# A change to a kernel

A Trainium2 kernel in raw Bass. Each change is traced through the code before it is run; then its result is given, and at the end why.

## The inputs

From the reference program:

~~~python
kernel_name = 'mk_macaron_d1_jaxref_r8_dc1da6'
~~~

The reference program's inputs, by name, type and shape:

~~~text
L0_attn_x: float32 [16, 256, 128]
L0_attn_Wq: float32 [128, 1024]
L0_attn_Wk: float32 [128, 1024]
L0_attn_Wv: float32 [128, 1024]
L0_attn_Wo: float32 [1024, 128]
L0_ffn_Wr: float32 [128, 8]
L0_ffn_br: float32 [8]
L0_ffn_W1: float32 [8, 128, 512]
L0_ffn_b1: float32 [8, 512]
L0_ffn_W2: float32 [8, 512, 128]
L0_ffn_b2: float32 [8, 128]
~~~

## The kernel

This version passes the check below. Parts that the changes do not touch are left out, as marked.

~~~python
from contextlib import ExitStack
import concourse.bass as bass
from concourse import mybir
F32 = mybir.dt.float32
F32R = mybir.dt.float32r
I32 = mybir.dt.int32
U32 = mybir.dt.uint32
ALU = mybir.AluOpType
ACT = mybir.ActivationFunctionType
AX = mybir.AxisListType
P = 128
BATCH, SEQ, D = 16, 256, 128
HEADS, HEAD = 16, 64
EXPERTS, DFF = 8, 512
TILES = BATCH * SEQ // P
QT = SEQ // P
PARTS = 2
PT = TILES // PARTS
NGP = PT + EXPERTS
NG = PARTS * NGP
# ... lines 21 to 24 left out
ROW = 4
RING = 4
C_ID, C_LOW, C_ONE = 0, P, 2 * P
C_ROPE = 3 * P
# ... lines 29 to 35 stand in the diff
    c = np.zeros((P, C_ALL), f)
    c[:, C_ID:C_ID + P] = np.eye(P, dtype=f)
    c[:, C_LOW:C_LOW + P] = np.triu(np.ones((P, P), f), 1)
    c[:, C_ONE:C_ONE + P] = 1
    pos = np.arange(SEQ, dtype=f)
    i = np.arange(HEAD // 2, dtype=f)
    cos, sin = [], []
    for s in (1.0, 4.0, 16.0):
        freq = f(1.0) / np.power(f(10000.0 * s), f(2.0) * i / f(HEAD), dtype=f)
        ang = pos[:, None] * freq[None, :]
        cos.append(np.cos(ang))
        sin.append(np.sin(ang))
    cos = np.mean(np.stack(cos), 0, dtype=f)
    sin = np.mean(np.stack(sin), 0, dtype=f)
    scale = f(HEAD) ** f(-0.5)
    for n, (a, b) in enumerate(((cos, cos), (sin, -sin))):
        t = np.concatenate([a, b], 1).reshape(QT, P, HEAD).transpose(1, 0, 2).reshape(P, QT * HEAD)
        at = C_ROPE + n * QT * HEAD
        c[:, at:at + QT * HEAD] = t * scale
        c[:, at + 2 * QT * HEAD:at + 3 * QT * HEAD] = t
# ... lines 56 to 66 stand in the diff
            return ctx.enter_context(nc.sbuf_tensor(name, shape, dt))
        def sem(name):
            return ctx.enter_context(nc.semaphore(name))
# ... lines 70 to 76 stand in the diff
        b1_col = sb("b1_col", [P, EXPERTS * FC])
# ... lines 78 to 84 stand in the diff
        w_lo = sb("w_lo", [P, 6, 512], F32R)
        Wo = sb("Wo", [P, HEADS // 2, D])
        stats = sb("stats", [P, TILES, 6])
        mv = sb("mv", [P, TILES, 2])
        ln = sb("ln", [P, 6, TILES])
        rstd = ln[:, 5, :]
# ... lines 91 to 114 stand in the diff
        V = sb("V", [P, 2, QT, 512])
        negmax = sb("negmax", [P, 2, QT])
        total = sb("total", [P, 2, QT])
        recip = sb("recip", [P, 2, QT])
        E = sb("E", [P, 4, QT, SEQ])
        W1_raw = (E[:, :, :, :].rearrange("p r t s -> p (r t s)"), V[:, :, :, :].rearrange("p h t s -> p (h t s)"))
        W1_HALF = EXPERTS * DFF // 2
        ET = sb("ET", [P, 2, QT * SEQ])
        OT = shared[:, :].rearrange("p (j s) -> p j s", j=HEADS // 2)
        ident = con[:, C_ID:C_ID + P]
        lower = con[:, C_LOW:C_LOW + P]
        ones_sq = con[:, C_ONE:C_ONE + P]
        def table(kind, which, tt):
            at = C_ROPE + ((2 * kind + which) * QT + tt) * HEAD
            return con[:, at:at + HEAD]
        x_in = [sem(f"x_in{n}") for n in range(4)]
        con_in = sem("con_in")
# ... lines 132 to 134 left out
        const_set = sem("const_set")
        zero_fill = sem("zero_fill")
# ... lines 137 to 140 left out
        w_lo_set = sem("w_lo_set")
# ... lines 142 to 152 left out
        def ffn_sems(n):
# ... lines 154 to 166 left out
            s.scattered = [sem(f"f{n}_scattered{k}") for k in range(PARTS)]
            s.xg_in = [sem(f"f{n}_xg_in{r}") for r in range(RING)]
            s.xt_mm = sem(f"f{n}_xt_mm")
# ... lines 170 to 173 left out
            s.ht_mm = sem(f"f{n}_ht_mm")
            s.ht_out = sem(f"f{n}_ht_out")
            s.y_mm = sem(f"f{n}_y_mm")
            s.y_out = sem(f"f{n}_y_out")
# ... lines 178 to 183 stand in the diff
        ln2_var = sem("ln2_var")
        ln2_sqrt = sem("ln2_sqrt")
        xn_set = sem("xn_set")
        xT_mm = sem("xT_mm")
# ... lines 188 to 193 left out
        turn_mm = sem("turn_mm")
# ... lines 195 to 204 left out
        pv_mm = sem("pv_mm")
        ot_set = sem("ot_set")
        wo_mm = sem("wo_mm")
        wo_added = sem("wo_added")
# ... lines 209 to 234 stand in the diff
                        store(part, q * RING + (r - behind), r)
            for j in range(NG - behind, NG):
                store(PARTS - 1, j, j % RING)
        def ffn_tensor(pe, s, n):
            for part in range(PARTS):
                if part == 0 and n == 1:
                    continue
                for g in range(part * PT // ROW, (part + 1) * PT // ROW):
                    turn_rows(pe, s, g)
                    if g == 0:
                        pe.wait_ge(small_in, 16 * 4)
                        pe.transpose(bank[5][:, 0:EXPERTS * FC], b1_rows[:, :],
                                     con[0:EXPERTS * FC, C_ID:C_ID + EXPERTS * FC]).then_inc(b1_turned, 1)
                    if g > part * PT // ROW:
                        logits(pe, s, g - 1)
                logits(pe, s, (part + 1) * PT // ROW - 1)
                rank(pe, s, part)
            def turn_x(j, r, q):
# ... lines 253 to 259 stand in the diff
            def expert(r):
                return pe.snap(experts[r % RING], min_val=0, max_val=EXPERTS - 1)
            def slot(q, r, w1=True, th=True, tx=True, w2=True, ahead=True):
                j, p = q * RING + r, r % 2
                if w1:
                    e = expert(r)
                    pe.wait_ge(s.xt_lo_out, j + 1)
                    if not (isinstance(j, int) and j < 2):
                        pe.wait_ge(s.h_out, j - 1)
                    for a, (xs, ws) in enumerate(((XT_hi, W1_hi), (XT_hi, W1_lo), (XT_lo, W1_hi))):
                        mm = pe.matmul(bank[1 + p][:, :], xs[:, p, :], ws[:, bass.ds(e * DFF, DFF)],
                                       start=(a == 0), stop=(a == 2))
                    mm.then_inc(s.h_mm, 1)
                    if ahead:
                        load_expert(q, r + 1)
                if th:
                    pe.wait_ge(s.h_out, j)
                    if not (isinstance(j, int) and j < 3):
                        pe.wait_ge(s.ht_out, j - 2)
                    for c in range(FC):
                        mm = pe.transpose(bank[3 + (1 - p)][:, c * P:(c + 1) * P],
                                          Hs[:, 1 - p, c * P:(c + 1) * P], ident)
                    mm.then_inc(s.ht_mm, 1)
                if tx:
                    turn_x(j + 2, (r + 2) % RING, q + (r + 2) // RING)
                if w2:
                    e2 = expert(r - 2)
                    pe.wait_ge(s.ht_out, j - 1)
                    if not (isinstance(j, int) and j < 4):
                        pe.wait_ge(s.y_out, j - 3)
                    for c in range(FC):
                        mm = pe.matmul(bank[5 + p][:, 0:D], HT[:, p, c, :],
                                       W2[:, bass.ds(e2 * (FC * D) + c * D, D)],
                                       start=(c == 0), stop=(c == FC - 1))
                    mm.then_inc(s.y_mm, 1)
            pe.wait_ge(s.routed, PARTS)
# ... lines 296 to 303 left out
            with pe.Fori(1, NG // RING - 1) as q:
                for r in range(RING):
                    slot(q, r)
            for r in range(RING):
                slot(NG // RING - 1, r, tx=r < 2, ahead=r < RING - 1)
            slot(NG // RING, 0, w1=False, tx=False)
            slot(NG // RING, 1, w1=False, th=False, tx=False)
        def turn_rows(pe, s, g):
            pe.wait_ge(s.normed, ROW * (g + 1))
# ... lines 313 to 319 stand in the diff
            cols = slice(part * PT * EXPERTS, (part + 1) * PT * EXPERTS)
            pe.matmul(bank[3][:, cols], lower, R[:, 3, cols], start=True, stop=True)
            pe.matmul(bank[4][:, cols], ones_sq, R[:, 3, cols], start=True, stop=True).then_inc(s.ranked, 1)
        def logits(pe, s, g):
            pe.wait_ge(s.turned_out, g + 1)
            for k in range(ROW):
                t = g * ROW + k
                mm = pe.matmul(bank[LOGIT_BANK][:, t * EXPERTS:(t + 1) * EXPERTS], XNT[:, g % 2, k * P:(k + 1) * P],
                               Wr[:, :], start=True, stop=True)
            mm.then_inc(s.logits, 1)
# ... lines 330 to 334 left out
        def turned_out(act, s, g):
# ... lines 336 to 338 left out
            act.activation(XNT[:, g % 2, :], bank[g % 2][:, :], ACT.Copy).then_inc(s.turned_out, 1)
        def ffn_scalar(act, s, n):
# ... lines 341 to 360 left out
            def copy_x(j, p):
                act.wait_ge(s.xt_mm, j + 1)
                if not (isinstance(j, int) and j < 2):
                    act.wait_ge(s.h_mm, j - 1)
                act.activation(XT_hi[:, p, :], bank[X_BANK[p]][:, 0:P], ACT.Copy).then_inc(s.xt_hi_out, 1)
            def slot(j, p, xt=True):
# ... lines 367 to 369 left out
                act.activation(Hs[:, p, :], bank[1 + p][:, :], ACT.Copy).then_inc(s.h_out, 1)
# ... lines 371 to 382 left out
            slot(NG - 3, 1)
            slot(NG - 2, 0, xt=False)
            slot(NG - 1, 1, xt=False)
        def norm_stats(dve, sl, s_var, s_sqrt, count):
            link(dve, dve.tensor_scalar(ln[:, 0, sl], mv[:, sl, 1], EPS, None, ALU.add))
# ... lines 388 to 393 left out
            link(dve, dve.reciprocal(rstd[:, sl], ln[:, 3, sl]))
        def row_stats(dve, part):
            for t in range(part * PT, (part + 1) * PT):
                if t % 8 == 0:
                    dve.wait_ge(x_in[t // 8], 16)
                ins = dve.bn_stats(stats[:, t, :], X[:, t, :])
            link(dve, ins)
        def aggregate(dve, tiles):
            for t in tiles:
                ins = dve.bn_aggr(mv[:, t, :], stats[:, t, :])
# ... lines 404 to 410 stand in the diff
            dve.wait_ge(w1_hi_set, 2)
            for k in range(2):
                cols = slice(k * W1_HALF, (k + 1) * W1_HALF)
                dve.tensor_tensor(W1_lo[:, cols], W1_raw[k], W1_hi[:, cols].bitcast(F32), ALU.subtract
                                  ).then_inc(w1_lo_set, 1)
        def ffn_vector(dve, s, n):
            if n == 0:
                for part in range(PARTS):
# ... lines 419 to 425 left out
            else:
                dve.wait_ge(wo_added, BATCH)
                for t in range(TILES - QT, TILES):
                    ins = dve.bn_stats(stats[:, t, :], X[:, t, :])
                link(dve, ins)
                aggregate(dve, range(TILES - QT, TILES))
# ... lines 432 to 436 left out
        def route(dve, s, n, part):
            if n == 0 and part == 0:
                dve.wait_ge(b1_turned, 1)
                dve.tensor_copy(b1_col[:, :], bank[5][:, 0:EXPERTS * FC]).then_inc(b1_set, 1)
                dve.wait_ge(b1_set, 1)
                dve.wait_ge(con_in, 16)
                dve.wait_ge(small_in, 16 * 4)
            def te(ap):
                return ap.rearrange("p (t e) -> p t e", e=EXPERTS)
            def et(ap):
                return ap.rearrange("p (e t) -> p e t", t=PT)
            def by_tile(v):
                return v.unsqueeze(2).to_broadcast([P, PT, EXPERTS])
            full = [P, PT, EXPERTS]
            desc = con[:, C_DESC:C_DESC + EXPERTS].unsqueeze(1).to_broadcast(full)
            sl = of_part(part)
            cols = slice(part * PT * EXPERTS, (part + 1) * PT * EXPERTS)
            lg, sh, cand, oh, ex, cnt, inc, exc = (R[:, k, cols] for k in range(8))
            mx, cm, se = (small[:, k, sl] for k in range(3))
            n_of, n_tiles, upto, before, adj = (small[:, k, part * PT:part * PT + EXPERTS] for k in range(3, 8))
            place_f, gate = small[:, 8, sl], small[:, 9, sl]
            dve.wait_ge(s.logits, (part + 1) * PT // ROW)
            link(dve, dve.tensor_tensor(te(lg), te(bank[LOGIT_BANK][:, cols]),
                                        br_all[:, :].unsqueeze(1).to_broadcast(full), ALU.add))
            link(dve, dve.tensor_reduce(mx, te(lg), AX.X, ALU.max))
            dve.tensor_tensor(te(sh), te(lg), by_tile(mx), ALU.subtract).then_inc(s.shifted, 1)
            link(dve, dve.tensor_tensor(te(cand), te(lg), by_tile(mx), ALU.is_equal))
            link(dve, dve.tensor_tensor(te(cand), te(cand), desc, ALU.mult))
            link(dve, dve.tensor_reduce(cm, te(cand), AX.X, ALU.max))
# ... lines 466 to 472 stand in the diff
            thr = con[:, C_THR:C_THR + PT].unsqueeze(1).to_broadcast([P, EXPERTS, PT])
            link(dve, dve.tensor_tensor(et(cand), n_of.unsqueeze(2).to_broadcast([P, EXPERTS, PT]), thr, ALU.is_gt))
            link(dve, dve.tensor_reduce(n_tiles, et(cand), AX.X, ALU.add))
            link(dve, dve.tensor_tensor_scan(upto, ones[:, 0:EXPERTS], n_tiles, 0.0, ALU.mult, ALU.add))
# ... lines 477 to 479 left out
            link(dve, dve.tensor_tensor(et(inc), et(exc), adj.unsqueeze(2).to_broadcast([P, EXPERTS, PT]), ALU.add))
            link(dve, dve.tensor_tensor(te(cand), te(bank[3][:, cols]),
                                        et(inc).rearrange("p e t -> p t e"), ALU.add))
            link(dve, dve.tensor_tensor(cand, cand, oh, ALU.mult))
            link(dve, dve.tensor_reduce(place_f, te(cand), AX.X, ALU.add))
            dve.tensor_copy(place[:, sl], place_f).then_inc(s.placed, 1)
            tiles = slice(part * NGP, (part + 1) * NGP)
            le = [P, NGP, EXPERTS - 1]
            link(dve, dve.tensor_tensor(first_le[:, part, :, :], upto[:, 0:EXPERTS - 1].unsqueeze(1).to_broadcast(le),
                                        con[:, C_TIX:C_TIX + NGP].unsqueeze(2).to_broadcast(le), ALU.is_le))
            link(dve, dve.tensor_reduce(expert_f[:, tiles], first_le[:, part, :, :], AX.X, ALU.add))
            dve.tensor_copy(expert_of[:, tiles], expert_f[:, tiles]).then_inc(s.routed, 1)
            dve.wait_ge(s.exped, part + 1)
            link(dve, dve.tensor_reduce(se, te(ex), AX.X, ALU.add))
            link(dve, dve.reciprocal(gate, se))
# ... lines 495 to 501 stand in the diff
            dve.wait_ge(s.routed, PARTS)
            experts = [dve.alloc_register(f"dve_f{n}_expert{r}") for r in range(RING)]
            def load_expert(q, r):
                dve.reg_load(experts[r % RING], expert_of[0:1, bass.ds(q * RING + r, 1)])
            def expert(r):
                return dve.snap(experts[r % RING], min_val=0, max_val=EXPERTS - 1)
            def relu(q, r, ahead=True):
# ... lines 509 to 511 left out
                if not (isinstance(j, int) and j < 2):
                    dve.wait_ge(s.y_mm, j - 1)
                for c in range(FC):
                    ins = dve.tensor_scalar(HT[:, p, c, :], bank[3 + p][:, c * P:(c + 1) * P],
                                            b1_col[:, bass.ds(e * FC + c, 1)], 0.0, ALU.add, ALU.max)
# ... lines 517 to 532 stand in the diff
            load_expert(0, 0)
            for j in range(3):
                x_lo(j, j)
            for j in range(RING):
                relu(0, j)
                x_lo(j + 3, j + 3)
                if j >= 1:
# ... lines 540 to 579 stand in the diff
                pool.wait_ge(w_hi_set, 1)
# ... lines 581 to 598 stand in the diff
        FIRST_QK_BANK = (4, 5, 6)
        ACT_PROBS = (0, 8, 10)
        REST_AT = 1 + PT // 4
        V_AT = ((4, 5), (6, 7))
        PROB_LAG, TURN_LAG, PV_LAG = 2, 3, 4
        def behind(b, h, lag):
            return (b - 1, h - lag + HEADS) if h < lag else (b, h - lag)
        def pe_turn_x(pe, b, first=False):
# ... lines 607 to 609 left out
            for t in range(QT):
                mm = pe.transpose(bank[TX_BANK][:, t * P:(t + 1) * P], xn[:, t, :], ident)
            mm.then_inc(xT_mm, 1)
        def pe_project(pe, tau, half, m):
            kind, t = m // QT, m % QT
            bk = m % 2
            n = tau if isinstance(tau, int) else tau[0]
            if m == 0:
                pe.wait_ge(xT_lo_set, (tau - half) // 2 + 1 if isinstance(tau, int) else tau[1] + 1)
# ... lines 619 to 625 left out
            for a, (xs, ws) in enumerate(((xT_hi, w_hi), (xT_hi, w_lo), (xT_lo, w_hi))):
                mm = pe.matmul(bank[bk][:, :], xs[:, t * P:(t + 1) * P], ws[:, 2 * kind + half, :],
                               start=(a == 0), stop=(a == 2))
            mm.then_inc(proj_mm, 1)
        def pe_turn_qk(pe, n, half, j, wo_before=None, at=QK_BANK):
# ... lines 631 to 636 left out
            for kind in range(2):
                for t in range(QT):
                    mm = pe.transpose(bank[at][:, (kind * QT + t) * P:(kind * QT + t + 1) * P],
                                      rot[:, kind, t, j * P:(j + 1) * P], ident)
            mm.then_inc(turn_mm, 1)
        def pe_scores(pe, b, h, first=False):
# ... lines 643 to 650 left out
            for t in range(QT):
                for a, (x1, x2) in enumerate(((0, 0), (0, 1), (1, 0))):
                    mm = pe.matmul(bank[2 + h % 2][:, t * SEQ:(t + 1) * SEQ], q[x1][:, t * P:(t + 1) * P], k[x2],
                                   start=(a == 0), stop=(a == 2))
            mm.then_inc(score_mm, 1)
        def pe_turn_e(pe, b, h, first=False):
# ... lines 657 to 663 left out
            for kt in range(QT):
                for t in range(QT):
                    mm = pe.transpose(bank[4 + h % 2][:, kt * SEQ + t * P:kt * SEQ + (t + 1) * P],
                                      E[:, h % 4, t, kt * P:(kt + 1) * P], ident)
            mm.then_inc(et_mm, 1)
        def pe_pv(pe, b, h, first=False):
# ... lines 670 to 676 left out
            for kt in range(QT):
                mm = pe.matmul(bank[7][at:at + HEAD, 0:SEQ], V[:, half, kt, i * HEAD:(i + 1) * HEAD],
                               ET[:, h % 2, kt * SEQ:(kt + 1) * SEQ], start=(kt == 0), stop=(kt == QT - 1))
            mm.then_inc(pv_mm, 1)
        def pe_wo(pe, b, b_prev, last=False):
# ... lines 682 to 684 left out
            for t in range(QT):
                for j in range(HEADS // 2):
                    mm = pe.matmul(bank[LAST_WO_BANK if last else WO_BANK][:, t * D:(t + 1) * D], OT[:, j, t * P:(t + 1) * P], Wo[:, j, :],
                                   start=(j == 0), stop=(j == HEADS // 2 - 1))
            mm.then_inc(wo_mm, 1)
        def pe_batch(pe, b, first=False, last=False):
            for half in range(2):
# ... lines 692 to 695 left out
                for i in range(HALF):
# ... lines 697 to 710 left out
                    if last and half == 1 and i >= HALF - PT // ROW:
                        g = i - (HALF - PT // ROW)
                        if g == 0:
                            pe.wait_ge(v_set, 2 * 2 * BATCH)
                            pe.wait_ge(qk_lo_set, 4 * 2 * BATCH)
# ... lines 716 to 720 left out
        def attention_tensor(pe):
            pe.wait_ge(w_lo_set, 1)
# ... lines 723 to 739 left out
        def act_hi(act, n, half, j, at=QK_BANK):
            act.wait_ge(turn_mm, 4 * n + j + 1)
            act.activation(qk_hi[:, half, j, :, :], bank[at][:, :].rearrange("p (k s) -> p k s", k=2),
                           ACT.Copy).then_inc(qk_hi_set, 1)
        def act_v(act, n, half, t):
            act.wait_ge(proj_mm, 6 * n + 5 + t)
            act.activation(V[:, half, t, :], bank[t % 2][:, :], ACT.Copy).then_inc(v_set, 1)
        def act_x_hi(act, b):
            act.wait_ge(xT_mm, b + 1)
            act.activation(xT_hi[:, :], bank[TX_BANK][:, 0:SEQ], ACT.Copy).then_inc(xT_hi_set, 1)
        def act_ot(act, b, j, first=False):
# ... lines 751 to 753 left out
            act.activation(OT[:, j, :], bank[7][:, 0:SEQ], ACT.Copy).then_inc(ot_set, 1)
        def act_et(act, b, h, first=False):
# ... lines 756 to 758 left out
            act.activation(ET[:, h % 2, :], bank[4 + h % 2][:, :], ACT.Copy).then_inc(et_set, 1)
        def act_exp(act, b, h, first=False):
# ... lines 761 to 772 left out
        def act_batch(act, b, first=False, last=False):
# ... lines 774 to 822 left out
        def dve_xn(dve, b, first=False):
# ... lines 824 to 835 left out
        def dve_rope(dve, n, half, m, first=False):
# ... lines 837 to 845 left out
            dve.tensor_tensor(rot_w[:, pb, :].rearrange("p (h j d) -> p h j d", j=2, h=HALF)[:, :, ::-1, :],
                              src.rearrange("p (h j d) -> p h j d", j=2, h=HALF),
                              table(kind, 1, t).rearrange("p (j d) -> p j d", j=2).unsqueeze(1)
                              .to_broadcast([P, HALF, 2, HEAD // 2]), ALU.mult).then_inc(rope_w, 1)
        def dve_lo(dve, n, half, j, at=QK_BANK):
# ... lines 851 to 853 left out
        def dve_max(dve, b, h):
            dve.wait_ge(score_mm, HEADS * b + h + 1)
            dve.tensor_reduce(negmax[:, h % 2, :], bank[2 + h % 2][:, :].rearrange("p (t s) -> p t s", t=QT),
                              AX.X, ALU.max, negate=True).then_inc(max_set, 1)
# ... lines 858 to 866 left out
        def dve_wo(dve, b, last=False):
# ... lines 868 to 871 left out
        def dve_measure(dve, b):
            dve.wait_ge(wo_added, b + 1)
            for t in range(QT):
                row = bass.ds(b * QT + t, 1)
                dve.bn_stats(stats[:, row, :].squeeze(1), X[:, row, :].squeeze(1)).then_inc(ffn[1].measured, 1)
        def dve_batch(dve, b, first=False, last=False, rest=False):
            for half in range(2):
# ... lines 879 to 881 left out
                for i in range(HALF):
# ... lines 883 to 887 left out
                    if not (first and h < PROB_LAG):
                        dve_prob(dve, *behind(b, h, PROB_LAG))
# ... lines 890 to 894 left out
                    if half == 0 and i == 4 and not last:
# ... lines 896 to 898 left out
                    if half == 0 and i == 6 and not last:
                        dve_x_lo(dve, b + 1)
                    if half == 0 and i == 7 and not first:
                        dve_measure(dve, b - 1)
                    if last and half == 1 and i == 1:
# ... lines 904 to 911 stand in the diff
                        t = PT + (b - 1) * 4 + (i - 4)
                        add_back(dve, ffn[0], t)
                        dve.wait_ge(ffn[0].added, t + 1)
                        dve.bn_stats(stats[:, bass.ds(t, 1), :].squeeze(1),
                                     X[:, bass.ds(t, 1), :].squeeze(1)).then_inc(ffn[0].measured, 1)
        def attention_vector(dve):
# ... lines 918 to 924 left out
            for g in range(PT // ROW, TILES // ROW):
                dve.wait_ge(ffn[0].gathered[g], 16 * ROW)
            with dve.Fori(1, REST_AT) as b:
                dve_batch(dve, b, rest=True)
            dve.wait_ge(ffn[0].measured, TILES)
            aggregate(dve, range(PT - RING, TILES))
            norm_stats(dve, slice(PT - RING, TILES), ln2_var, ln2_sqrt, 2)
            with dve.Fori(REST_AT, BATCH - 1) as b:
                dve_batch(dve, b)
            dve_batch(dve, BATCH - 1, last=True)
            for h in range(HEADS - PROB_LAG, HEADS):
                dve_prob(dve, BATCH - 1, h)
            dve.wait_ge(ffn[1].measured, TILES - QT)
            route(dve, ffn[1], 1, 0)
            aggregate(dve, range(PT, TILES - QT))
            dve_wo(dve, BATCH - 1, last=True)
            dve.wait_ge(wo_added, BATCH)
        def pool_rot(pool, n, m):
            pool.wait_ge(rope_w, 4 * n + m + 1)
            if m == 0 and not (isinstance(n, int) and n == 0):
                pool.wait_ge(turn_mm, 4 * n)
# ... lines 946 to 952 stand in the diff
            for n in range(1, 3):
                for m in range(4):
                    pool_rot(pool, n, m)
                for t in range(PT + (n - 1) * PT // 2, PT + n * PT // 2):
                    gather(pool, ffn[0], t)
# ... lines 958 to 963 stand in the diff
                             w1[k * EXPERTS // 2:(k + 1) * EXPERTS // 2].rearrange("e p f -> p e f")).then_inc(w1_in, 16)
        @block.sync
        def _(sp):
            sp.dma_start(con[:, :], consts).then_inc(con_in, 16)
            for g in range(4):
                sp.dma_start(X[:, 8 * g:8 * g + 8, :], x_t[:, 8 * g:8 * g + 8, :]).then_inc(x_in[g], 16)
            sp.dma_start(Wr[:, :], wr).then_inc(small_in, 16)
            sp.dma_start(br_all[:, :], br.rearrange("(a e) -> a e", a=1).to_broadcast([P, EXPERTS])).then_inc(small_in, 16)
            sp.dma_start(b1_rows[:, :], b1.rearrange("e (c p) -> (e c) p", p=P)).then_inc(small_in, 16)
            sp.dma_start(b2_all[:, :], b2.rearrange("(a e) d -> a (e d)", a=1).to_broadcast([P, EXPERTS * D])
# ... lines 974 to 981 stand in the diff
            for k, w in enumerate((wq, wk, wv)):
# ... lines 983 to 992 stand in the diff
            sp.wait_ge(out_done, 16 * (TILES // ROW))
        @block.tensor
        def _(pe):
            pe.wait_ge(con_in, 16)
            ffn_tensor(pe, ffn[0], 0)
            attention_tensor(pe)
            ffn_tensor(pe, ffn[1], 1)
        @block.scalar
        def _(act):
            ffn_scalar(act, ffn[0], 0)
            attention_scalar(act)
# ... lines 1004 to 1017 stand in the diff
            ffn_gpsimd(pool, ffn[0], 0)
            attention_gpsimd(pool)
            ffn_gpsimd(pool, ffn[1], 1)
def even_odd(w):
    return w.reshape(D, HEADS, HEAD // 2, 2).transpose(0, 1, 3, 2).reshape(D, HEADS * HEAD)
def kernel(L0_attn_x, L0_attn_Wq, L0_attn_Wk, L0_attn_Wv, L0_attn_Wo, L0_ffn_Wr, L0_ffn_br, L0_ffn_W1, L0_ffn_b1,
           L0_ffn_W2, L0_ffn_b2):
    import numpy as np
    import concourse.bacc as bacc
    from concourse.bass_utils import run_bass_kernel_spmd
    arrays = {
        "x": np.asarray(L0_attn_x), "wq": even_odd(np.asarray(L0_attn_Wq)), "wk": even_odd(np.asarray(L0_attn_Wk)),
        "wv": np.asarray(L0_attn_Wv), "wo": np.asarray(L0_attn_Wo), "wr": np.asarray(L0_ffn_Wr),
        "br": np.asarray(L0_ffn_br), "w1": np.asarray(L0_ffn_W1), "b1": np.asarray(L0_ffn_b1),
        "w2": np.asarray(L0_ffn_W2), "b2": np.asarray(L0_ffn_b2), "consts": constants(),
    }
    arrays = {f"in_{name}": np.ascontiguousarray(a) for name, a in arrays.items()}
    nc = bacc.Bacc("TRN2", target_bir_lowering=False, num_devices=1)
    args = [nc.dram_tensor(name, a.shape, mybir.dt.from_np(a.dtype), kind="ExternalInput").ap()
            for name, a in arrays.items()]
    out = nc.dram_tensor("out_0", (BATCH, SEQ, D), F32, kind="ExternalOutput").ap()
# ... lines 1039 to 1041 left out
~~~

## The check

Each version is built for the chip and then run in the instruction-level simulator with its race detector on. The run must end, and the outputs must be finite and agree with the reference within bounds. A version can fail by a data race, a semaphore race, a deadlock, NaN or inf, wrong values, a read of memory that it has not written, or a refusal by the build. The simulator fills memory that was never written with NaN and refuses most reads of bytes that still belong to an earlier tile. The race detector takes semaphore waits and drains, with what follows from them, as order. Queue order serves between TensorE's matmuls and transposes, except in the row-tile case below; on another engine it does not order a compute instruction's write after an earlier compute instruction's read, whatever the distance. It also counts as data races, when nothing orders them, two engines on one PSUM bank and 32-partition quadrant, reads included; two matmuls from different row tiles of one tiling mode into one bank and quadrant; and two Pool instructions in which different Q7 cores both read or both write the same 16 partitions, the cores being counted from each operand's start partition. A wait on an engine's compute instruction covers its earlier compute instructions. Most reads of SBUF or PSUM bytes last written under another tensor's name are refused, padding included.

## Change 1, to the kernel above

~~~diff
--- before.py
+++ after.py
@@ -29,7 +29,8 @@
 C_DESC = C_ROPE + 4 * QT * HEAD
 C_THR = C_DESC + EXPERTS
 C_TIX = C_THR + PT
-C_ALL = C_TIX + NGP
+C_TOKEN = C_TIX + NGP
+C_ALL = C_TOKEN + PT + NGP
 def constants():
     import numpy as np
     f = np.float32
@@ -56,11 +57,14 @@
     c[:, C_DESC:C_DESC + EXPERTS] = np.arange(EXPERTS, 0, -1)
     c[:, C_THR:C_THR + PT] = P * np.arange(PT)
     c[:, C_TIX:C_TIX + NGP] = np.arange(NGP)
+    c[:, C_TOKEN:C_TOKEN + PT + NGP] = P * np.arange(PT + NGP)[None, :] + np.arange(P)[:, None]
     return c
 def macaron_kernel(nc, x, wq, wk, wv, wo, wr, br, w1, b1, w2, b2, consts, out):
     x_t = x.rearrange("b (n p) d -> p (b n) d", p=P)
     out_t = out.rearrange("b (n p) d -> p (b n) d", p=P)
-    grouped_x = [nc.dram_tensor(f"grouped_x{k}", [NGP * P, D], F32).ap() for k in range(PARTS)]
+    WIDTH = (D, D + 1)
+    grouped_x = [nc.dram_tensor(f"grouped_x{k}", [NGP * P, WIDTH[k]], F32).ap() for k in range(PARTS)]
+    results = nc.dram_tensor("results", [(PT + NGP) * P, D], F32).ap()
     grouped_y = [nc.dram_tensor(f"grouped_y{k}", [NGP * P, D], F32).ap() for k in range(PARTS)]
     with ExitStack() as ctx:
         def sb(name, shape, dt=F32):
@@ -70,7 +74,7 @@
         bank = [ctx.enter_context(nc.psum_tensor(f"bank{n}", [P, 512], F32)) for n in range(8)]
         con = sb("con", [P, C_ALL])
         X = sb("X", [P, TILES, D])
-        XN = sb("XN", [P, TILES, D])
+        XN = sb("XN", [P, TILES, D + 1])
         W1_hi = sb("W1_hi", [P, EXPERTS * DFF], F32R)
         W2 = sb("W2", [P, EXPERTS * FC * D])
         b1_rows = sb("b1_rows", [EXPERTS * FC, P])
@@ -78,7 +82,7 @@
         b2_all = sb("b2_all", [P, EXPERTS * D])
         Wr = sb("Wr", [P, EXPERTS])
         br_all = sb("br_all", [P, EXPERTS])
-        zero = sb("zero", [P, D])
+        blank = sb("blank", [P, D + 1])
         ones = sb("ones", [P, PT * EXPERTS])
         w_raw = sb("w_raw", [P, 6, 512])
         w_hi = sb("w_hi", [P, 6, 512], F32R)
@@ -91,24 +95,26 @@
         XNT = sb("XNT", [P, 2, ROW * P])
         R = sb("R", [P, 8, TILES * EXPERTS])
         small = sb("small", [P, 12, TILES])
-        first_le = sb("first_le", [P, PARTS, NGP, EXPERTS - 1])
         expert_f = sb("expert_f", [P, NG])
         expert_of = sb("expert_of", [P, NG], I32)
         place = sb("place", [P, TILES], U32)
         half_gate = sb("half_gate", [P, TILES])
-        XG = sb("XG", [P, RING, D])
+        XG = sb("XG", [P, RING, D + 1])
+        token = sb("token", [P, NGP + 1], U32)
         XT_hi = sb("XT_hi", [P, 2, P], F32R)
         XT_lo = sb("XT_lo", [P, 2, P], F32R)
         shared = sb("shared", [P, 4 * DFF])
         Hs = shared[:, 0:2 * DFF].rearrange("p (r f) -> p r f", r=2)
         HT = shared[:, 2 * DFF:4 * DFF].rearrange("p (r c t) -> p r c t", r=2, c=FC)
         Y = sb("Y", [P, RING, D])
+        first_le = Y[:, :, :].rearrange("p r d -> p (r d)")[:, 0:PARTS * NGP * (EXPERTS - 1)].rearrange(
+            "p (k n e) -> p k n e", k=PARTS, e=EXPERTS - 1)
         xn = sb("xn", [P, QT, D])
         xT_hi = sb("xT_hi", [P, SEQ], F32R)
         xT_lo = sb("xT_lo", [P, SEQ], F32R)
         rot_u = sb("rot_u", [P, 2, 512])
         rot_w = sb("rot_w", [P, 2, 512])
-        rot = XN[:, 0:2 * QT * 4, :].rearrange("p (k t c) d -> p k t (c d)", k=2, t=QT)
+        rot = w_raw[:, 0:2 * QT, :].rearrange("p (k t) c -> p k t c", k=2)
         qk_hi = sb("qk_hi", [P, 2, PAIRS, 2, SEQ], F32R)
         qk_lo = sb("qk_lo", [P, 2, PAIRS, 2, SEQ], F32R)
         W1_lo = qk_hi[:, :, :, :, :].rearrange("p h j k s -> p (h j k s)")
@@ -178,6 +184,8 @@
             s.y_stored = [sem(f"f{n}_y_stored{r}") for r in range(RING)]
             s.gathered = [sem(f"f{n}_gathered{r}") for r in range(TILES // ROW)]
             s.added = sem(f"f{n}_added")
+            s.token_set = sem(f"f{n}_token_set")
+            s.y_sent = [sem(f"f{n}_y_sent{r}") for r in range(RING)]
             s.measured = sem(f"f{n}_measured")
             return s
         ffn = [ffn_sems(0), ffn_sems(1)]
@@ -209,26 +217,27 @@
         attn_done = wo_added
         block = ctx.enter_context(nc.Block())
         LOGIT_BANK, X_BANK = 6, (0, 7)
-        def ffn_load_store(sp, s):
+        def ffn_load_store(sp, s, n):
             def load(part, j, r, free):
-                if free is not None:
+                if n == 1 and part == 1 and not (isinstance(j, int) and j < NGP + RING - 1):
+                    sp.wait_ge(s.token_set, free - (NGP - 1))
+                elif free is not None:
                     sp.wait_ge(s.xt_mm, free)
-                sp.dma_start(XG[:, r, :], grouped_x[part][bass.ds((j - part * NGP) * P, P), :]).then_inc(s.xg_in[r], 16)
+                sp.dma_start(XG[:, r, 0:WIDTH[part]], grouped_x[part][bass.ds((j - part * NGP) * P, P), :]
+                             ).then_inc(s.xg_in[r], 16)
             def store(part, j, r):
+                if n == 1 and part == 1:
+                    return
                 sp.wait_ge(s.y_out, j + 1)
                 sp.dma_start(grouped_y[part][bass.ds((j - part * NGP) * P, P), :], Y[:, r, :]).then_inc(s.y_stored[r], 16)
             behind = 2 * RING
             for part in range(PARTS):
                 sp.wait_ge(s.scattered[part], 16 * PT)
+                for j in range(part * NGP, part * NGP + behind):
+                    load(part, j, j % RING, j - RING + 1 if j >= RING else None)
+                    if part == 1:
+                        store(0, j - behind, j % RING)
                 first = part * NGP // RING
-                if part == 0:
-                    for j in range(behind):
-                        load(0, j, j % RING, j - RING + 1 if j >= RING else None)
-                else:
-                    with sp.Fori(first, first + behind // RING) as q:
-                        for r in range(RING):
-                            load(part, q * RING + r, r, q * RING + (r - RING + 1))
-                            store(part - 1, q * RING + (r - behind), r)
                 with sp.Fori(first + behind // RING, first + NGP // RING) as q:
                     for r in range(RING):
                         load(part, q * RING + r, r, q * RING + (r - RING + 1))
@@ -253,7 +262,7 @@
                 pe.wait_ge(s.xg_in[r], (q + 1) * 16)
                 if not (isinstance(j, int) and j < 2):
                     pe.wait_ge(s.xt_lo_out, j - 1)
-                pe.transpose(bank[X_BANK[r % 2]][:, 0:P], XG[:, r, :], ident).then_inc(s.xt_mm, 1)
+                pe.transpose(bank[X_BANK[r % 2]][:, 0:P], XG[:, r, 0:D], ident).then_inc(s.xt_mm, 1)
             experts = [pe.alloc_register(f"f{n}_expert{r}") for r in range(RING)]
             def load_expert(q, r):
                 pe.reg_load(experts[r % RING], expert_of[0:1, bass.ds(q * RING + r, 1)])
@@ -313,7 +322,7 @@
             if g >= 2:
                 pe.wait_ge(s.turned_out, g - 1)
             for k in range(ROW):
-                mm = pe.transpose(bank[g % 2][:, k * P:(k + 1) * P], XN[:, g * ROW + k, :], ident)
+                mm = pe.transpose(bank[g % 2][:, k * P:(k + 1) * P], XN[:, g * ROW + k, 0:D], ident)
             mm.then_inc(s.turned, 1)
         def rank(pe, s, part):
             pe.wait_ge(s.onehot, part + 1)
@@ -404,7 +413,7 @@
             link(dve, ins)
         def normalise(dve, s, tiles):
             for t in tiles:
-                dve.tensor_scalar(XN[:, t, :], X[:, t, :], mv[:, t, 0:1], rstd[:, t:t + 1],
+                dve.tensor_scalar(XN[:, t, 0:D], X[:, t, :], mv[:, t, 0:1], rstd[:, t:t + 1],
                                   ALU.subtract, ALU.mult).then_inc(s.normed, 1)
         def split_w1(dve, n):
             dve.wait_ge(w1_in, 16 * 2 * (n + 1))
@@ -466,7 +475,7 @@
             dve.tensor_tensor(te(oh), te(cand), by_tile(cm), ALU.is_equal).then_inc(s.onehot, 1)
             dve.wait_ge(s.ranked, part + 1)
             link(dve, dve.tensor_copy(et(cnt), te(bank[4][:, cols]).rearrange("p t e -> p e t")))
-            dve.wait_ge(const_set, 2)
+            dve.wait_ge(const_set, 3)
             link(dve, dve.tensor_tensor_scan(inc, ones[:, :], cnt, 0.0, ALU.mult, ALU.add))
             link(dve, dve.tensor_tensor(exc, inc, cnt, ALU.subtract))
             link(dve, dve.tensor_reduce(n_of, et(cnt), AX.X, ALU.add))
@@ -495,7 +504,7 @@
             link(dve, dve.tensor_scalar(half_gate[:, sl], gate, 0.5, None, ALU.mult))
         def add_back(dve, s, t):
             row = slice(t, t + 1) if isinstance(t, int) else bass.ds(t, 1)
-            dve.scalar_tensor_tensor(out=X[:, row, :].squeeze(1), in0=XN[:, row, :].squeeze(1),
+            dve.scalar_tensor_tensor(out=X[:, row, :].squeeze(1), in0=XN[:, row, 0:D].squeeze(1),
                                      scalar=half_gate[:, row], in1=X[:, row, :].squeeze(1),
                                      op0=ALU.mult, op1=ALU.add).then_inc(s.added, 1)
         def multiply(dve, s, n):
@@ -517,16 +526,21 @@
                 ins.then_inc(s.ht_out, 1)
                 if ahead:
                     load_expert(q, r + 1)
-            def x_lo(j, r):
+            def x_lo(j, r, tokens=False):
                 dve.wait_ge(s.xt_hi_out, j + 1)
+                if tokens:
+                    dve.tensor_copy(token[:, bass.ds(j - (NGP - 1), 1)], XG[:, r % RING, D:D + 1]
+                                    ).then_inc(s.token_set, 1)
                 if not (isinstance(j, int) and j < 2):
                     dve.wait_ge(s.h_mm, j - 1)
                 dve.tensor_tensor(XT_lo[:, r % 2, :], bank[X_BANK[r % 2]][:, 0:P], XT_hi[:, r % 2, :].bitcast(F32),
                                   ALU.subtract).then_inc(s.xt_lo_out, 1)
-            def add_b2(j, r, stores):
+            def add_b2(j, r, stores, sent=False):
                 e = expert(r)
                 dve.wait_ge(s.y_mm, j + 1)
-                if stores is not None:
+                if sent:
+                    dve.wait_ge(s.y_sent[r], (stores - NGP // RING) * 16)
+                elif stores is not None:
                     dve.wait_ge(s.y_stored[r], stores * 16)
                 dve.tensor_tensor(Y[:, r, :], bank[5 + r % 2][:, 0:D], b2_all[:, bass.ds(e * D, D)],
                                   ALU.add).then_inc(s.y_out, 1)
@@ -540,40 +554,49 @@
                     add_b2(j - 1, j - 1, None)
             last = NG // RING - 1
             back = NG // RING - PT // RING
-            def turn(q, groups, end=False):
+            def turn(q, groups, end=False, tokens=False, sent=False):
                 for r in range(RING):
                     relu(q, r, ahead=not (end and r == RING - 1))
                     if not end or r + 3 < RING:
-                        x_lo(q * RING + (r + 3), r + 3)
+                        x_lo(q * RING + (r + 3), r + 3, tokens)
                     t = (q - back) * RING + r
                     if groups:
                         add_back(dve, s, t)
-                    add_b2(q * RING + (r - 1), (r - 1) % RING, q if r else q - 1)
+                    add_b2(q * RING + (r - 1), (r - 1) % RING, q if r else q - 1,
+                           sent=sent or (n == 1 and isinstance(q, int) and q == NGP // RING + 1 and r >= 1))
                     if groups:
                         if n == 0:
                             dve.wait_ge(s.added, t + 1)
                             dve.bn_stats(stats[:, bass.ds(t, 1), :].squeeze(1),
                                          X[:, bass.ds(t, 1), :].squeeze(1)).then_inc(s.measured, 1)
-            for first, end, groups in ((1, back, ()), (back, back + PT // RING // 2, (0, 1)),
-                                       (back + PT // RING // 2, last, (2, 3))):
+            half_back = back + PT // RING // 2
+            ranges = ((back, half_back, (0, 1)), (half_back, last, (2, 3)))
+            part_1 = NGP // RING
+            if n == 0:
+                ranges = ((1, back, ()),) + ranges
+            else:
+                ranges = ((1, part_1 - 1, ()), (part_1 - 1, part_1 + 1, ())) + ranges
+            for first, end, groups in ranges:
+                if n == 1 and first == back:
+                    for q in range(part_1 + 1, back):
+                        turn(q, (), tokens=True)
                 for g in groups:
                     dve.wait_ge(s.gathered[g], 16 * ROW)
                 with dve.Fori(first, end) as q:
-                    turn(q, groups)
+                    turn(q, groups, tokens=n == 1 and first >= part_1 - 1, sent=n == 1 and first >= back)
             if n == 0:
                 dve.wait_ge(s.measured, PT - RING)
                 aggregate(dve, range(PT - RING))
                 norm_stats(dve, slice(0, PT - RING), ln2_var, ln2_sqrt, 1)
-            turn(last, True, end=True)
-            add_b2(NG - 1, RING - 1, NG // RING - 1)
+            turn(last, True, end=True, tokens=n == 1, sent=n == 1)
+            add_b2(NG - 1, RING - 1, NG // RING - 1, sent=n == 1)
         def ffn_gpsimd(pool, s, n):
             for part in range(PARTS):
                 pool.wait_ge(s.placed, part + 1)
-                if n == 0 and part == 0:
-                    pool.wait_ge(zero_fill, 16 * PARTS)
+                pool.wait_ge(zero_fill, 16 * (PARTS if n == 0 else PARTS + 1))
                 for t in range(part * PT, (part + 1) * PT):
                     pool.indirect_dma_start(out=grouped_x[part], out_offset=bass.IndirectOffsetOnAxis(ap=place[:, t:t + 1], axis=0),
-                                            in_=XN[:, t, :], in_offset=None).then_inc(s.scattered[part], 16)
+                                            in_=XN[:, t, 0:WIDTH[part]], in_offset=None).then_inc(s.scattered[part], 16)
             if n == 0:
                 pool.wait_ge(attn_w_in, 16 * 7)
                 pool.tensor_copy(w_hi[:, :, :], w_raw[:, :, :]).then_inc(w_hi_set, 1)
@@ -581,18 +604,22 @@
                 pool.tensor_tensor(w_lo[:, :, :], w_raw[:, :, :], w_hi[:, :, :].bitcast(F32),
                                    ALU.subtract).then_inc(w_lo_set, 1)
             results_stored(pool, s, 0)
-            for t in range(PT):
+            for t in range(PT if n == 0 else ROW):
                 gather(pool, s, t)
             if n == 1:
-                results_stored(pool, s, 1)
-                for t in range(PT, TILES):
-                    gather(pool, s, t)
+                for k in range(NGP):
+                    pool.wait_ge(s.y_out, NGP + k + 1)
+                    pool.wait_ge(s.token_set, k + 2)
+                    pool.indirect_dma_start(out=results, out_offset=bass.IndirectOffsetOnAxis(ap=token[:, k + 1:k + 2], axis=0),
+                                            in_=Y[:, k % RING, :], in_offset=None).then_inc(s.y_sent[k % RING], 16)
+                    if ROW + k < PT:
+                        gather(pool, s, ROW + k)
         def results_stored(pool, s, part):
             for r in range(RING):
                 pool.wait_ge(s.y_stored[r], 16 * (part + 1) * (NGP // RING))
             pool.wait_ge(s.scattered[part], 16 * PT)
         def gather(pool, s, t):
-            pool.indirect_dma_start(out=XN[:, t, :], out_offset=None, in_=grouped_y[t // PT],
+            pool.indirect_dma_start(out=XN[:, t, 0:D], out_offset=None, in_=grouped_y[t // PT],
                                     in_offset=bass.IndirectOffsetOnAxis(ap=place[:, t:t + 1], axis=0)
                                     ).then_inc(s.gathered[t // ROW], 16)
         WO_BANK, LAST_WO_BANK, TX_BANK, QK_BANK = 6, 7, 0, 6
@@ -904,8 +931,6 @@
                         dve.wait_ge(ffn[1].measured, PT)
                         aggregate(dve, range(PT))
                         norm_stats(dve, of_part(0), ffn[1].var_ready, ffn[1].sqrt_ready, 1)
-                    if last and half == 1 and i == 2:
-                        dve.wait_ge(turn_mm, 4 * 2 * BATCH)
                     if last and half == 1 and 2 <= i < 2 + PT // ROW:
                         normalise(dve, ffn[1], range((i - 2) * ROW, (i - 1) * ROW))
                     if half == 1 and i >= 4 and rest:
@@ -946,7 +971,7 @@
             pool.tensor_tensor(rot[:, m // QT, m % QT, :], rot_u[:, m % 2, :], rot_w[:, m % 2, :],
                                ALU.add).then_inc(rot_set, 1)
         def attention_gpsimd(pool):
-            pool.wait_ge(ffn[0].added, PT)
+            pool.wait_ge(w_lo_set, 1)
             for m in range(4):
                 pool_rot(pool, 0, m)
             results_stored(pool, ffn[0], 1)
@@ -958,6 +983,9 @@
             with pool.Fori(3, 2 * BATCH) as n:
                 for m in range(4):
                     pool_rot(pool, n, m)
+        def blank_rows(sp, k):
+            sp.dma_start(grouped_x[k].rearrange("(n p) d -> p n d", p=P),
+                         blank[:, 0:WIDTH[k]].unsqueeze(1).to_broadcast([P, NGP, WIDTH[k]])).then_inc(zero_fill, 16)
         def load_w1(sp):
             for k in range(2):
                 sp.dma_start(W1_raw[k].rearrange("p (e f) -> p e f", e=EXPERTS // 2),
@@ -974,8 +1002,7 @@
                          ).then_inc(small_in, 16)
             sp.wait_ge(const_set, 1)
             for k in range(PARTS):
-                sp.dma_start(grouped_x[k].rearrange("(n p) d -> p n d", p=P),
-                             zero[:, :].unsqueeze(1).to_broadcast([P, NGP, D])).then_inc(zero_fill, 16)
+                blank_rows(sp, k)
             load_w1(sp)
             sp.dma_start(W2[:, :].rearrange("p (e c d) -> p e c d", e=EXPERTS, c=FC),
                          w2.rearrange("e (c p) d -> p e c d", p=P)).then_inc(ffn_w_in, 16)
@@ -983,10 +1010,18 @@
                 for half in range(2):
                     sp.dma_start(w_raw[:, 2 * k + half, :], w[:, 512 * half:512 * half + 512]).then_inc(attn_w_in, 16)
             sp.dma_start(Wo[:, :, :], wo.rearrange("(j p) d -> p j d", p=P)).then_inc(attn_w_in, 16)
-            ffn_load_store(sp, ffn[0])
+            ffn_load_store(sp, ffn[0], 0)
+            sp.dma_start(grouped_x[1].rearrange("(n p) d -> p n d", p=P)[:, :, D],
+                         con[:, C_TOKEN + PT:C_TOKEN + PT + NGP], allow_slow_non_contiguous=True).then_inc(zero_fill, 16)
             sp.wait_ge(pv_mm, HEADS * BATCH)
             load_w1(sp)
-            ffn_load_store(sp, ffn[1])
+            ffn_load_store(sp, ffn[1], 1)
+            for r in range(RING):
+                sp.wait_ge(ffn[1].y_sent[r], 16 * (NGP // RING))
+            for g in range(PT // ROW, TILES // ROW):
+                sp.dma_start(XN[:, ROW * g:ROW * g + ROW, 0:D],
+                             results[P * (ROW * g - PT):P * (ROW * g - PT + ROW), :].rearrange("(n p) d -> p n d", p=P)
+                             ).then_inc(ffn[1].gathered[g], 16)
             for g in range(TILES // ROW):
                 sp.wait_ge(ffn[1].added, ROW * (g + 1))
                 sp.dma_start(out_t[:, ROW * g:ROW * g + ROW, :], X[:, ROW * g:ROW * g + ROW, :]).then_inc(out_done, 16)
@@ -1004,14 +1039,16 @@
             ffn_scalar(act, ffn[1], 1)
         @block.vector
         def _(dve):
-            dve.memset(zero[:, :], 0.0).then_inc(const_set, 1)
+            dve.memset(blank[:, :], 0.0).then_inc(const_set, 1)
+            dve.wait_ge(con_in, 16)
+            dve.tensor_copy(XN[:, PT:TILES, D], con[:, C_TOKEN:C_TOKEN + PT]).then_inc(const_set, 1)
             dve.memset(ones[:, :], 1.0).then_inc(const_set, 1)
             ffn_vector(dve, ffn[0], 0)
             attention_vector(dve)
             ffn_vector(dve, ffn[1], 1)
             for t in range(PT, TILES):
                 if t % ROW == 0:
-                    dve.wait_ge(ffn[1].gathered[t // ROW], 16 * ROW)
+                    dve.wait_ge(ffn[1].gathered[t // ROW], 16)
                 add_back(dve, ffn[1], t)
         @block.gpsimd
         def _(pool):
~~~

### Trace

1. Hunks, with PT=16, NGP=24, NG=48, TILES=32, RING=ROW=4.
- `con` gains 40 columns at `C_TOKEN`, value `128*col + p`.
- `grouped_x[1]` is 129 wide; new DRAM `results`, 40*128 rows.
- `XN`, `XG` widen to 129; `zero` becomes `blank`; new `token` [P,25] U32.
- `first_le` becomes a view of `Y`; `rot` a view of `w_raw`.
- New semaphores `token_set`, `y_sent[r]`.
- SP: loads wait on `token_set` for n=1, part 1; those stores are dropped; the first 8 loads of part 1 are unrolled.
- PE transposes, `normalise`, `add_back`, `gather` slice `0:D`.
- `route` waits `const_set` 3.
- `x_lo` copies `XG[:, r, D]` to `token`; `add_b2` waits `y_sent`; DVE loop ranges split for n=1.
- Pool: `zero_fill` wait per part; scatter of `Y` to `results`.
- DVE wait `turn_mm` removed; Pool attention start waits `w_lo_set` instead of `added`.
- SP: `blank_rows`, a third `zero_fill` DMA into column D, readback of `results` into `XN`.
- DVE prologue writes `XN[:, 16:32, D]`; the tail waits `gathered` 16.

2. Space. `XN` adds 128 B, `XG` 16, `blank` 4, `token` 100, `con` 160; `first_le` frees 2*24*7*4 = 1344 B. The net is a decrease. The view needs 336 of the 512 columns of `Y`, which fits.

3. `const_set`. DVE increments for `blank` (1), the token copy (2), `ones` (3). SP waits 1, `route` waits 3. One engine increments, so each value has one meaning.

4. Token values. Real rows carry 0..2047 from `XN[:, PT:TILES, D]`; padding rows carry 2048..5119 from the third DMA. All lie under 5120 rows and are unique. Column D of `XN` tiles 16..31 is no longer overwritten, since `rot` moved and all writers slice `0:D`. Part 0 moves only `0:D`.

5. The third `zero_fill` DMA overwrites column D of `grouped_x[1]`. Is it ordered after the ffn0 loads that read that column? It carries no wait of its own but follows `ffn_load_store(sp, ffn[0], 0)`, whose last store waits `y_out >= 48`. That follows `y_mm`, the PE transposes and their `xg_in` waits for all 48 loads, and `scattered[1]` was waited on SP. Closed. Pool waits 32 in ffn0, before the third DMA can exist (it follows from Pool's scatters), and 48 in ffn1. Both are full counts.

6. Does x_lo for n=1 cover each token? Ranges: back = 12-4 = 8, half_back = 10, last = 11, part_1 = 6. They are Fori(1,5), Fori(5,7) with tokens, unrolled q=7, Fori(8,10), Fori(10,11), last turn. The first token copy is q=5, r=0: j=23, column 0, count 1. The last is q=11, r=0: j=47, column 24, count 25. After tile j the count is j-22. Pool for k waits `token_set >= k+2`, tile 24+k, and reads column k+1, the column of tile 24+k. Consistent.

7. Tile 23 is a part 0 tile, loaded `0:D` only. Its copy reads `XG[:, 3, D]`, last written under `XG` by ffn0's load of tile 47 (part 1, 129 wide), so the bytes are written. Column 0 is never read. Can load 27 overwrite slot 3 first? `j < NGP + RING - 1` is false for 27, so it waits `token_set >= 24-23 = 1`, exactly that copy. Loads 24..26 replace slots of tiles 20..22, which have no token copy, and wait `xt_mm`. Load j in general waits j-26, the copy of tile j-4, which follows `xt_hi_out >= j-3` and so the transpose. The same wait chain puts the load of tile j before its copy.

8. `Y` ring for n=1. `add_b2` of tile J in slot r must follow the reader of tile J-4. Up to J=27 (q=7, r=0, slot 3, stores 6) it waits `y_stored[3] >= 96`, store of tile 23. J=28 (q=7, r=1) has `sent`, waits `y_sent[0] >= 16`, k=0. J=31 (q=8, r=0) waits `y_sent[3] >= 16`, k=3. J=47 waits `y_sent[3] >= 80`, k=19, tile 43. Each send on a slot follows a `y_out` that followed the previous send's completion, so one send per semaphore is in flight.

9. Is there a cycle? SP issues load j then store j-8 for j=24..31. Load 31 needs the copy of tile 27 (q=6, r=0), before which DVE did `add_b2(22)`, needing store 18, issued after load 26. Store 23 needs `y_out >= 24`, same step of q=6. Pool gathers tile 4+k after send k. DVE before q=8 waits `gathered[0]`, `[1]`: tiles 4..7 need k=3, `y_out >= 28` (q=7, r=0) and token 27. Before q=10, tiles up to 15 need k=11, `y_out >= 36`; tile 35 is added at q=9, r=0. No cycle.

10. Readback. SP waits `y_sent[r] >= 96` for all r, then loads `results` rows 0..2047, all written by real tokens. It overwrites `XN` tiles 16..31, read earlier by the scatter (SP waited `scattered[1]`) and PE. One DMA per group matches the wait of 16.

11. `rot` in `w_raw`. Shape [P,2,2,512] as before. `pool.wait_ge(w_lo_set, 1)` orders the first write after Pool's last read of `w_raw`. `rot` and `XN` no longer overlap, so the removed `turn_mm` wait has no job for `rot`. The ffn0 gathers in attention target tiles 16..31 after `results_stored`.

12. `first_le` in `Y`. ffn0 route writes precede every `add_b2` behind `link` and `s.routed`. In ffn1, `route(dve, ffn[1], 1, 0)` writes columns 0..167 and part 1 writes 168..335, slots 0, 1 and part of 2. Those slots were last read by ffn0's SP stores of tiles 44..46. Does DVE follow their completion? `results_stored(pool, ffn[0], 1)` waits `y_stored[r] >= 192`, all 12 stores per slot. Pool then gathers tiles 16..31, and DVE waits `ffn[0].gathered[g]` 64 for g=4..7 in `attention_vector`, well before the route. Closed. Stores read `Y` under its own name after `add_b2` fills the slot.

13. Operands. The F32 to U32 `tensor_copy` has SBUF operands and exact values below 2^24. The column D DMA makes 24 element descriptors per partition, far below 65,535 per engine, the limit in the Trainium skill's "DMA: Bandwidth & Descriptors". Offsets such as `(stores - 6) * 16` and `j - 23` are nonnegative where used.

14. One more look at dropping `pool.wait_ge(ffn[0].added, PT)`: `pool_rot` still waits `rope_w`, and the readers of `rot` on PE lie in omitted lines that are unchanged. Lines 419 to 425 and 432 to 436 are left out as well.

15. No fault follows from the printed lines. The riskiest new access is load 27 overwriting `XG[:, 3, D]` against the tile 23 copy, closed by `sp.wait_ge(s.token_set, free - (NGP - 1))`; next is `first_le` over `Y`, closed by the `gathered` waits. The forecast is a pass, with a residual risk from the register-indexed accesses and a build refusal.

Verdict before the run: it passes the check (chance of passing: 77 in 100).

### Result

The version passed the check.

## Why change 1 passed

A near version failed with a data race:

~~~text
RaceCondition: Single-core race (core 0)
WRITE(results) without proper synchronization with prior op WRITE(results) that updates f1_y_sent2 to 16, but this WRITE only waited on f1_y_sent2 >= 0. Both are SDMA packets (numbered per (queue, engine) ring, over the whole run, in the order their producers registered them): prior is packet #104 on SWDGE queue 0 (qPoolDynamic) engine 15; current is packet #108 on SWDGE queue 0 (qPoolDynamic) engine 15: same ring (engine 15), but no packet from #104 up to (not including) #108 carries DMB or WB, and a bit on the later packet itself orders nothing before it. Remedy: DMB or WB on the earlier pac [cut]
[cut]
~~~

From that version to this one (the hunks that bear on the fault; 2 others are left out):

~~~diff
--- before.py
+++ after.py
@@ -31,5 +31,5 @@
 C_TIX = C_THR + PT
 C_TOKEN = C_TIX + NGP
-C_ALL = C_TOKEN + PT + 1
+C_ALL = C_TOKEN + PT + NGP
 def constants():
     import numpy as np
@@ -58,5 +58,5 @@
     c[:, C_THR:C_THR + PT] = P * np.arange(PT)
     c[:, C_TIX:C_TIX + NGP] = np.arange(NGP)
-    c[:, C_TOKEN:C_TOKEN + PT + 1] = P * np.arange(PT + 1)[None, :] + np.arange(P)[:, None]
+    c[:, C_TOKEN:C_TOKEN + PT + NGP] = P * np.arange(PT + NGP)[None, :] + np.arange(P)[:, None]
     return c
 def macaron_kernel(nc, x, wq, wk, wv, wo, wr, br, w1, b1, w2, b2, consts, out):
@@ -65,5 +65,5 @@
     WIDTH = (D, D + 1)
     grouped_x = [nc.dram_tensor(f"grouped_x{k}", [NGP * P, WIDTH[k]], F32).ap() for k in range(PARTS)]
-    results = nc.dram_tensor("results", [(PT + 1) * P, D], F32).ap()
+    results = nc.dram_tensor("results", [(PT + NGP) * P, D], F32).ap()
     grouped_y = [nc.dram_tensor(f"grouped_y{k}", [NGP * P, D], F32).ap() for k in range(PARTS)]
     with ExitStack() as ctx:
@@ -1012,5 +1012,6 @@
             sp.dma_start(Wo[:, :, :], wo.rearrange("(j p) d -> p j d", p=P)).then_inc(attn_w_in, 16)
             ffn_load_store(sp, ffn[0], 0)
-            blank_rows(sp, 1)
+            sp.dma_start(grouped_x[1].rearrange("(n p) d -> p n d", p=P)[:, :, D],
+                         con[:, C_TOKEN + PT:C_TOKEN + PT + NGP], allow_slow_non_contiguous=True).then_inc(zero_fill, 16)
             sp.wait_ge(pv_mm, HEADS * BATCH)
             load_w1(sp)
@@ -1039,7 +1040,6 @@
         @block.vector
         def _(dve):
-            dve.memset(blank[:, 0:D], 0.0).then_inc(const_set, 1)
+            dve.memset(blank[:, :], 0.0).then_inc(const_set, 1)
             dve.wait_ge(con_in, 16)
-            dve.tensor_copy(blank[:, D:D + 1], con[:, C_TOKEN + PT:C_TOKEN + PT + 1]).then_inc(const_set, 1)
             dve.tensor_copy(XN[:, PT:TILES, D], con[:, C_TOKEN:C_TOKEN + PT]).then_inc(const_set, 1)
             dve.memset(ones[:, :], 1.0).then_inc(const_set, 1)
~~~

The exposed place is the scatter `out=results` with offsets `token[:, k + 1:k + 2]`. Send k waits on `y_out` and `token_set`, which order it only after send k-4 and earlier, so its rows must differ from its neighbours' rows. Real rows carry 0..2047. The DMA from `con[:, C_TOKEN + PT:C_TOKEN + PT + NGP]` into column D gives padding row p of tile n the token 128*(16+n)+p, 2048..5119, and `results` has `(PT + NGP) * P` = 5120 rows.

In the near version `blank[:, D:D + 1]` held 2048+p and `blank_rows` spread it over all 24 tiles, so padding in one partition of two tiles targeted one row. The message shows two writes to `results`. The first is send 2, which takes `f1_y_sent2` to 16. The second is likely send 3, 4 or 5, since send 6 follows tile 30's wait `y_sent[2] >= 16`.

The deciding rule is in the Trainium skill, "DMA: Bandwidth & Descriptors": DMAs on one engine and queue are unordered without the completion semaphore. The message's remedy names barrier bits; that page says the descriptor generators set those. Those rows are never read back, so harm on a chip is unlikely (not run).

The trace in hindsight. The forecast was right. Two side reasons in it are false, though no conclusion falls with them. Step 4 credits the safety of column D in `XN` tiles 16..31 partly to "since `rot` moved", but the removed `XN[:, 0:2 * QT * 4, :]` put `rot` on tiles 0..15; the `0:D` slices alone keep that column. Step 14 says the PE readers of `rot` lie in omitted lines, but `pe_turn_qk` prints its transposes of `rot[:, kind, t, j * P:(j + 1) * P]`; only lines 631 to 636 before them are left out. Step 4 decided it: "All lie under 5120 rows and are unique." It did not say that sends on different slots fewer than four apart are unordered, which is why uniqueness is needed; step 8 ordered sends within one slot only. Step 15 therefore ranked load 27 as riskiest, while the near run shows the fault on `results`. Step 5's chain from `y_out` back to the loads of part 1 is printed: `add_b2` waits `y_mm`, and the `xg_in` waits of `turn_x` stand earlier in PE's own queue. Step 12 leaned on the unprinted `link`. The result settles the doubts about register-indexed accesses and a build refusal, for the build and simulator only.

To carry over. When a change scatters tiles by data-held indices through several DMAs that no completion wait orders, check that padding rows get distinct destinations across those DMAs, not only within one.
